# A change to a kernel

A Trainium2 kernel in raw Bass. Each change is traced through the code before it is run; then its result is given, and at the end why.

## The inputs

From the reference program:

~~~python
kernel_name = 'mk_adj_resnorm_d2_adj_r2_614c04'
~~~

The reference program's inputs, by name, type and shape:

~~~text
x: float32 [8, 1024, 128]
adj: float32 [1024, 1024]
L0_gnn_Theta1: float32 [640, 128]
L0_gnn_bias: float32 [128]
L1_gnn_W: float32 [128, 128]
L1_gnn_a_src: float32 [128, 1]
L1_gnn_a_dst: float32 [128, 1]
~~~

## The kernel

This version passes the check below. Parts that the changes do not touch are left out, as marked.

~~~python
from contextlib import ExitStack
import concourse.bass as bass
from concourse import mybir
F32, F32R, BF16, U8 = mybir.dt.float32, mybir.dt.float32r, mybir.dt.bfloat16, mybir.dt.uint8
ALU = mybir.AluOpType
ACT = mybir.ActivationFunctionType
P = 128
B, N, F = 8, 1024, 128
K = N // P
PAIR = 2
GROUPS = B // PAIR
SLOTS = 2 * K
STEPS = PAIR * K
RING = 8
HB, MB = 2, 3
BANK = 512
HW = F + 3
PVW = F + 1
# ... lines 19 to 29 stand in the diff
    def level(self, t, i):
        return (t - self.first) * (self.per * self.unit) + (i + 1) * self.unit
def wait(eng, signal, t, i, up=None):
    level = signal.level(t, i)
    if up is not None:
        if not isinstance(level, int):
            register = eng.alloc_register()
            eng.reg_mov(register, level)
            level = register
        eng.wait_ge(up, 1)
    eng.wait_ge(signal.sem, level)
    if up is not None and not isinstance(level, int):
        eng.free_register(level)
def chebyshev_then_attention(nc, x, xt, adj, adjt, theta, bias, w, wt, a_src, a_dst, ident_in, out):
    with ExitStack() as ctx:
        def sb(name, shape, dt=F32):
            return ctx.enter_context(nc.sbuf_tensor(name, shape, dt))
        def sem(name):
            return ctx.enter_context(nc.semaphore(name))
        a_hi = sb("a_hi", [P, K, N], F32R)
        a_lo = sb("a_lo", [P, K, N], F32R)
        neg = sb("neg", [P, K, N], BF16)
        mask_t = sb("mask_t", [P, K, N], U8)
        y_hi = sb("y_hi", [P, K, PAIR * F], F32R)
        y_lo = sb("y_lo", [P, K, PAIR * F], F32R)
        z_hi = sb("z_hi", [P, K, PAIR * F], F32R)
        z_lo = sb("z_lo", [P, K, PAIR * F], F32R)
        xt_sb = sb("xt_sb", [P, K, PAIR, P])
        xn = sb("xn", [P, PAIR, K, F])
        xres = sb("xres", [P, PAIR, K, F])
# ... lines 60 to 65 stand in the diff
        t0 = sb("t0", [P, F])
        w_aug = sb("w_aug", [P, F + 2])
        ones = sb("ones", [P, P], F32R)
        bias_r = sb("bias_r", [P, PAIR * F], F32R)
        minus_half = sb("minus_half", [P, 2 * K])
        stats1 = sb("stats1", [P, PAIR, 6])
        mv1 = sb("mv1", [P, K, PAIR, 2])
        rstd1 = sb("rstd1", [P, K, PAIR])
        nmr1 = sb("nmr1", [P, K, PAIR])
        stats2 = sb("stats2", [P, PAIR, K, 6])
        mv2 = sb("mv2", [P, PAIR, K, 2])
        rstd2 = sb("rstd2", [P, PAIR, K])
        nmr2 = sb("nmr2", [P, PAIR, K])
        d_col = sb("d_col", [P, PAIR, K])
        d02 = sb("d02", [P, PAIR, K])
        dmax = sb("dmax", [P, K])
        logit = sb("logit", [P, K])
        m_col = sb("m_col", [P, K])
        ab_col = sb("ab_col", [P, PAIR, 2, K])
        rsum = sb("rsum", [P, PAIR, K])
        hop_ps = ctx.enter_context(nc.psum_tensor("hop_ps", [P, HB, BANK], F32))
        misc_ps = ctx.enter_context(nc.psum_tensor("misc_ps", [P, MB, BANK], F32))
        pv_ps = ctx.enter_context(nc.psum_tensor("pv_ps", [P, PV_BANKS, BANK], F32))
        d_row = nc.dram_tensor("d_row", [PAIR, P, K], F32, kind="Internal").ap()
        ab_row = nc.dram_tensor("ab_row", [PAIR, P, 2, K], F32, kind="Internal").ap()
        consts_in, theta_in = sem("consts_in"), sem("theta_in")
        a_in = [sem(f"a_in{k}") for k in range(K)]
        at_in = [sem(f"at_in{k}") for k in range(K)]
        a_hi_done, a_lo_done, neg_done, mask_done = sem("a_hi_done"), sem("a_lo_done"), sem("neg_done"), sem("mask_done")
        theta_done, wa_mm, w_done, half_done, bias_done, dve_setup = (
            sem("theta_done"), sem("wa_mm"), sem("w_done"), sem("half_done"), sem("bias_done"), sem("dve_setup"))
        xt_in = [Signal(sem(f"xt_in{c}"), 1, 0, 16) for c in range(K)]
        x_in = Signal(sem("x_in"), 1, 0, 16)
        y_mm, y_hi_done, y_lo_done = (Signal(sem(s), K, 0) for s in ("y_mm", "y_hi_done", "y_lo_done"))
        hop_mm = Signal(sem("hop_mm"), SLOTS, 0)
# ... lines 101 to 130 stand in the diff
        @block.sync
        def _(sp):
            for k in range(K):
                sp.dma_start(ring[:, k, :], adj[:, k, :]).then_inc(a_in[k], 16)
            for dst, src in ((ident[:], ident_in), (w_aug[:, 0:F], w)):
                sp.dma_start(dst, src).then_inc(consts_in, 16)
            sp.dma_start(xres[:, 1, 0, :], wt).then_inc(consts_in, 16)
            sp.dma_start(xres[:, 1, 1, 0:1], a_src).then_inc(consts_in, 16)
            sp.dma_start(xres[:, 1, 1, 1:2], a_dst).then_inc(consts_in, 16)
            sp.dma_start(xres[0:1, 1, 2, :], bias).then_inc(consts_in, 16)
            sp.dma_start(xres[1:2, 1, 2, :], bias).then_inc(consts_in, 16)
            sp.dma_start(xn[:], x[0]).then_inc(x_in.sem, 16)
            for k in range(K):
                sp.wait_ge(a_hi_done, k + 1)
# ... lines 145 to 177 stand in the diff
            pool.wait_ge(half_done, 1)
            def rstd1_of(t, c):
                wait(pool, mv1_done, t, c, half_done)
                nc.gpsimd.tensor_scalar(rstd1[:, c, :], mv1[:, c, :, 1], EPS, 1.0, ALU.add, ALU.mult)
                nc.gpsimd.tensor_scalar(nmr1[:, c, :], mv1[:, c, :, 0], -1.0, 0.0, ALU.mult, ALU.add).then_inc(eps1_done.sem, 1)
                wait(pool, eps1_done, t, c)
                nc.gpsimd.tensor_tensor(rstd1[:, c, :], rstd1[:, c, :], minus_half[:, 0:PAIR], ALU.pow).then_inc(rstd1_done.sem, 1)
                wait(pool, rstd1_done, t, c)
                nc.gpsimd.tensor_tensor(nmr1[:, c, :], nmr1[:, c, :], rstd1[:, c, :], ALU.mult).then_inc(nmr1_done.sem, 1)
            def norm2_of(t, b):
                wait(pool, mv2_done, t, b, half_done)
                nc.gpsimd.tensor_scalar(rstd2[:, b], mv2[:, b, :, 1], EPS, 1.0, ALU.add, ALU.mult)
                nc.gpsimd.tensor_scalar(nmr2[:, b], mv2[:, b, :, 0], -1.0, 0.0, ALU.mult, ALU.add).then_inc(eps2_done.sem, 1)
                wait(pool, eps2_done, t, b)
                nc.gpsimd.tensor_tensor(rstd2[:, b], rstd2[:, b], minus_half[:, 0:K], ALU.pow).then_inc(rstd2_done.sem, 1)
                wait(pool, rstd2_done, t, b)
# ... lines 194 to 216 stand in the diff
            act.dma_start(xres[:, 0, 0:5, :], theta).then_inc(theta_in, 16)
            for c in range(K):
                act.dma_start(xt_sb[:, c], xt[0][:, c]).then_inc(xt_in[c].sem, 16)
            def split_a_hi(k):
                act.wait_ge(a_in[k], 16)
                nc.scalar.copy(a_hi[:, k, :], ring[:, k, :]).then_inc(a_hi_done, 1)
            for k in range(K // 2):
                split_a_hi(k)
            def copy_y_hi(t, c):
                wait(act, y_mm, t, c)
                if not (isinstance(t, int) and t == 0):
                    wait(act, hop_mm, t - 1, K - 1)
                nc.scalar.copy(y_hi[:, c, :], misc_ps[:, c % MB, 0:PAIR * F]).then_inc(y_hi_done.sem, 1)
            def copy_z_hi(t, c):
                wait(act, hop_mm, t, c)
                if not (isinstance(t, int) and t == 0):
                    wait(act, hop_mm, t - 1, SLOTS - 1)
                nc.scalar.copy(z_hi[:, c, :], hop_ps[:, c % HB, 0:PAIR * F]).then_inc(z_hi_done.sem, 1)
            def normalise0(t, c):
                wait(act, nmr1_done, t, c)
                for b in range(PAIR):
                    last = nc.scalar.activation(xn[:, b, c, :], xn[:, b, c, :], ACT.Identity,
# ... lines 239 to 252 stand in the diff
            def exp(t, s):
                wait(act, z_done, t, s)
                nc.scalar.activation(ring[:, s % RING, :], ring[:, s % RING, :], ACT.Exp).then_inc(exp_done.sem, 1)
            def elu_parts(t, b):
                wait(act, rsum_done, t, b)
                flat = rows_ab[:, b]
                for i in range(K):
                    src = pv_ps[:, i // PV_PER_BANK, (i % PV_PER_BANK) * PVW + 1:(i % PV_PER_BANK + 1) * PVW]
# ... lines 261 to 305 stand in the diff
        @block.tensor
        def _(pe):
            pe.wait_ge(consts_in, 16 * 7)
            nc.tensor.matmul(pv_ps[:, 0, 0:2], xres[:, 1, 0, :], xres[:, 1, 1, 0:2], start=True, stop=True).then_inc(wa_mm, 1)
            pe.wait_ge(theta_done, 3)
            def transpose_x(t, c, layer0):
                wait(pe, xn_done, t - 1, c)
                misc_free(pe, t, K + c, layer0)
                for b in range(PAIR):
                    mm = nc.tensor.transpose(misc_ps[:, (K + c) % MB, b * P:(b + 1) * P], xn[:, b, c, :], ident[:])
# ... lines 316 to 322 stand in the diff
                    mm = nc.tensor.matmul(misc_ps[:, (2 * K + i) % MB, e * 256:e * 256 + F + 2],
                                          ring[:, XT_TILE + b, k * P:(k + 1) * P], w_aug[:], start=True, stop=True)
                mm.then_inc(h_mm.sem, 1)
            def project_y(t, c):
                wait(pe, xt_in[c], t, 0)
                misc_free(pe, t, c, True)
                for b in range(PAIR):
                    mm = nc.tensor.matmul(misc_ps[:, c % MB, b * F:(b + 1) * F], xt_sb[:, c, b, :], t24[:],
                                          start=True, stop=True)
                mm.then_inc(y_mm.sem, 1)
            def hop(t, first, together):
                second = first >= K
                hi, lo = (z_hi, z_lo) if second else (y_hi, y_lo)
                th = t0 if second else t13
                prev = first - HB
                if prev >= K:
                    wait(pe, x1_done, t, prev - K)
                elif prev >= 0:
                    wait(pe, z_lo_done, t, prev)
                elif not (isinstance(t, int) and t == 0):
                    wait(pe, x1_done, t - 1, prev + K)
                for k in range(K):
                    if first % K == 0:
                        wait(pe, z_lo_done if second else y_lo_done, t, k)
                    if isinstance(t, int) and first == 0:
                        pe.wait_ge(a_hi_done, k + 1)
                        pe.wait_ge(a_lo_done, k + 1)
                    for slot in range(first, first + together):
                        c = slot % K
                        dst = hop_ps[:, slot % HB, 0:PAIR * F]
                        for n, (sta, mov) in enumerate(((a_hi, hi), (a_hi, lo), (a_lo, hi))):
                            last = k == K - 1 and n == 2
                            if last:
                                for b in range(PAIR):
                                    nc.tensor.matmul(dst[:, b * F:(b + 1) * F], xt_sb[:, c, b, :], th[:],
                                                     start=False, stop=False)
                                if second:
                                    nc.tensor.matmul(dst, ones[:], bias_r[:], start=False, stop=False)
                            mm = nc.tensor.matmul(dst, sta[:, k, c * P:(c + 1) * P], mov[:, k, :],
# ... lines 362 to 399 stand in the diff
            v = nc.vector
            chain = [0]
            def link(ins):
                chain[0] += 1
                ins.then_inc(dve_setup, 1)
                dve.wait_ge(dve_setup, chain[0])
            dve.wait_ge(theta_in, 16)
            th = xres[:, 0]
            link(v.tensor_tensor(t24[:], th[:, 2, :], th[:, 4, :], ALU.add))
            v.tensor_tensor(t0[:], th[:, 0, :], t24[:], ALU.subtract).then_inc(theta_done, 1)
            v.tensor_tensor(t13[:], th[:, 1, :], th[:, 3, :], ALU.add).then_inc(theta_done, 1)
            dve.wait_ge(theta_done, 2)
            v.tensor_scalar(t24[:], t24[:], 2.0, None, ALU.mult).then_inc(theta_done, 1)
            dve.wait_ge(consts_in, 16 * 7)
            link(v.memset(haug[:, :, :, 0:1], 1.0))
            link(v.memset(xres[:, 1, 3, :], 1.0))
            link(v.tensor_copy(ones[:], xres[:, 1, 3, :]))
            link(v.memset(xres[:, 1, 4, :], 0.0))
            link(v.tensor_copy(bias_r[:, 0:F], xres[:, 1, 4, :]))
            link(v.tensor_copy(bias_r[:, F:2 * F], xres[:, 1, 4, :]))
            two = slice(0, 2)
            link(v.tensor_copy(bias_r[two, 0:F], xres[two, 1, 2, :]))
            link(v.tensor_tensor(xres[two, 1, 3, :], xres[two, 1, 2, :], bias_r[two, 0:F].bitcast(F32), ALU.subtract))
            link(v.tensor_scalar(xres[two, 1, 4, :], bias_r[two, 0:F].bitcast(F32), ident[two, 0:1], None, ALU.mult))
            for b in range(PAIR):
                link(v.scalar_tensor_tensor(bias_r[two, b * F:(b + 1) * F], xres[two, 1, 3, :], ident[two, 1:2],
                                            xres[two, 1, 4, :], ALU.mult, ALU.add))
            def split_a_lo(k):
                dve.wait_ge(a_hi_done, k + 1)
                v.tensor_tensor(a_lo[:, k, :], ring[:, k, :], a_hi[:, k, :].bitcast(F32), ALU.subtract).then_inc(a_lo_done, 1)
            def neg_of(k):
                dve.wait_ge(a_lo_done, k + 1)
                link(v.tensor_scalar(neg[:, k, :], ring[:, k, :], 0.0, MASKED, ALU.is_le, ALU.mult))
                diag = ring[:, k, k * P:(k + 1) * P]
                link(v.tensor_tensor(diag, diag, ident[:], ALU.add))
                v.tensor_scalar(neg[:, k, k * P:(k + 1) * P], diag, 0.0, MASKED, ALU.is_le, ALU.mult).then_inc(neg_done, 1)
            def mask_of(k):
                dve.wait_ge(at_in[k], 16)
                link(v.tensor_scalar(mask_t[:, k, :], ring[:, k, :], 0.0, None, ALU.is_gt))
                diag = ring[:, k, k * P:(k + 1) * P]
                link(v.tensor_tensor(diag, diag, ident[:], ALU.add))
                v.tensor_scalar(mask_t[:, k, k * P:(k + 1) * P], diag, 0.0, None, ALU.is_gt).then_inc(mask_done, 1)
            def sub_y_lo(t, c):
                wait(dve, y_hi_done, t, c)
                v.tensor_tensor(y_lo[:, c, :], misc_ps[:, c % MB, 0:PAIR * F], y_hi[:, c, :].bitcast(F32),
                                ALU.subtract).then_inc(y_lo_done.sem, 1)
            def sub_z_lo(t, c):
                wait(dve, z_hi_done, t, c)
                v.tensor_tensor(z_lo[:, c, :], hop_ps[:, c % HB, 0:PAIR * F], z_hi[:, c, :].bitcast(F32),
                                ALU.subtract).then_inc(z_lo_done.sem, 1)
            def residual0(t, c):
                if c == 0:
                    wait(dve, x_in, t, 0)
                wait(dve, hop_mm, t, K + c)
                v.scalar_tensor_tensor(xn[:, :, c, :], hop_ps[:, c % HB, 0:PAIR * F].rearrange("p (b f) -> p b f", b=PAIR),
                                       0.0, xn[:, :, c, :], ALU.max, ALU.add).then_inc(x1_done.sem, 1)
                wait(dve, x1_done, t, c)
                for b in range(PAIR):
                    last = v.bn_stats(stats1[:, b, :], xn[:, b, c, :])
                last.then_inc(bn1_done.sem, 1)
                wait(dve, bn1_done, t, c, theta_done)
                for b in range(PAIR):
                    last = v.bn_aggr(mv1[:, c, b, :], stats1[:, b, :])
                last.then_inc(mv1_done.sem, 1)
            def d_columns(t, b):
                wait(dve, h_ev, t, (b + 1) * K // 2 - 1)
                v.tensor_copy(d_col[:, b, :], haug[:, b, :, F + 2])
                v.tensor_scalar(d02[:, b, :], haug[:, b, :, F + 2], ALPHA, None, ALU.mult).then_inc(d_ready.sem, 1)
# ... lines 468 to 474 stand in the diff
                wait(dve, max_done, t, b * K + k, theta_done)
            def ab_columns(t, b):
                s = haug[:, b, :, F + 1]
                v.tensor_tensor(logit[:], s, dmax[:], ALU.add).then_inc(logit_done.sem, 1)
                wait(dve, logit_done, t, b)
                v.scalar_tensor_tensor(m_col[:], logit[:], ALPHA, logit[:], ALU.mult, ALU.max).then_inc(m_done.sem, 1)
                wait(dve, m_done, t, b)
                v.tensor_tensor(ab_col[:, b, 0, :], s, m_col[:], ALU.subtract)
                v.scalar_tensor_tensor(ab_col[:, b, 1, :], s, ALPHA, m_col[:], ALU.mult, ALU.subtract).then_inc(ab_ready.sem, 1)
            def exponent(t, s):
                b, k = divmod(s, K)
                if k == 0:
                    wait(dve, ab_in[b], t, 0)
                wait(dve, t2_done, t, s)
                tile = ring[:, s % RING, :].rearrange("p (k q) -> p k q", k=K)
                v.scalar_tensor_tensor(tile, rows_ab[:, b].rearrange("p a n -> p (a n)").rearrange("p (q a k) -> p a k q", a=2, k=K)[:, 0],
                                       haug[:, b, k, F + 2:F + 3], tile, ALU.add, ALU.max).then_inc(z_done.sem, 1)
            def mask_p(t, s):
                wait(dve, exp_done, t, s)
                v.scalar_tensor_tensor(ring[:, s % RING, :], ring[:, s % RING, :], 1.0, mask_t[:, s % K, :],
                                       ALU.min, ALU.mult).then_inc(p_done.sem, 1)
            def row_sums(t, b):
                wait(dve, pv_mm, t, (b + 1) * K - 1)
                for bank in range(PV_BANKS):
                    lo, hi = bank * PV_PER_BANK, min(K, (bank + 1) * PV_PER_BANK)
                    last = v.reciprocal(rsum[:, b, lo:hi], pv_ps[:, bank, 0:(hi - lo - 1) * PVW + 1:PVW])
# ... lines 501 to 514 stand in the diff
                    last = v.bn_aggr(mv2[:, b, k, :], stats2[:, b, k, :])
# ... lines 516 to 556 stand in the diff
    import concourse.bacc as bacc
    from concourse.bass_utils import run_bass_kernel_spmd
    x, adj = np.asarray(inputs["x"]), np.asarray(inputs["adj"])
    theta, w = np.asarray(inputs["L0_gnn_Theta1"]), np.asarray(inputs["L1_gnn_W"])
    blocks = theta.shape[0] // F
    by_block = lambda a: a.reshape(P, K, P, K).transpose(0, 1, 3, 2).reshape(P, K, N)
    laid = {
        "x": x.reshape(GROUPS, PAIR, P, K, F).transpose(0, 2, 1, 3, 4),
        "xt": x.reshape(GROUPS, PAIR, P, K, F).transpose(0, 4, 3, 1, 2),
        "adj": by_block(adj),
        "adjt": by_block(adj.T),
        "theta": theta.reshape(blocks, F, F).transpose(1, 0, 2),
        "bias": np.asarray(inputs["L0_gnn_bias"]).reshape(1, F),
        "w": w,
        "wt": w.T,
        "a_src": np.asarray(inputs["L1_gnn_a_src"]),
        "a_dst": np.asarray(inputs["L1_gnn_a_dst"]),
        "ident_in": np.eye(P, dtype=np.float32),
    }
    laid = {name: np.ascontiguousarray(a) for name, a in laid.items()}
    nc = bacc.Bacc("TRN2", target_bir_lowering=False, num_devices=1)
    aps = {name: nc.dram_tensor(f"in_{name}", a.shape, mybir.dt.from_np(a.dtype), kind="ExternalInput").ap()
           for name, a in laid.items()}
    out = nc.dram_tensor("out_0", [GROUPS, P, PAIR, K, F], F32, kind="ExternalOutput").ap()
# ... lines 581 to 583 left out
    return got.reshape(GROUPS, P, PAIR, K, F).transpose(0, 2, 1, 3, 4).reshape(B, N, F)
~~~

## The check

Each version is built for the chip and then run in the instruction-level simulator with its race detector on. The run must end, and the outputs must be finite and agree with the reference within bounds. A version can fail by a data race, a semaphore race, a deadlock, NaN or inf, wrong values, a read of memory that it has not written, or a refusal by the build. The simulator fills memory that was never written with NaN and refuses most reads of bytes that still belong to an earlier tile.

## Change 1, to the kernel above

~~~diff
--- before.py
+++ after.py
@@ -19,11 +19,14 @@
 PV_PER_BANK = BANK // PVW
 PV_BANKS = -(-K // PV_PER_BANK)
 ALPHA, EPS, MASKED = 0.2, 1e-5, -1e30
-XT_TILE, D_TILE, JUNK_TILE = 3, 5, 7
-MAXES = {1: (0, (0, 1)), 2: (0, (2, 3)), 3: (0, (4, 5)), 4: (0, (6, 7)), 5: (1, (0, 1, 2)), 6: (1, (3, 4, 5)), 7: (1, (6, 7))}
-STEPS_IN = {slot: (2 * (slot - K), 2 * (slot - K) + 1) for slot in range(K, SLOTS)}
-PV_IN = {9: (0, 1), 10: (2, 3), 11: (4, 5), 12: (6, 7), 14: (8, 9, 10), 15: (11, 12, 13), SLOTS: (14, 15)}
-EPI_SLOT = 13
+XT_TILE, D_TILE = 0, 2
+LEFT = 12
+MAXES = {1: (0, (0, 1)), 2: (0, (2, 3)), 3: (0, (4, 5)), 5: (0, (6, 7)), 6: (1, (0, 1, 2)), 7: (1, (3, 4, 5)), 8: (1, (6, 7))}
+STEPS_IN = {8: (0,), 9: (1, 2), 10: (3, 4), 11: (5, 6), 12: (7, 8), 13: (9,), 14: (10,), 15: (11,)}
+PV_IN = {9: (0,), 10: (1, 2), 11: (3, 4), 12: (5, 6), 13: (7,), 15: (8, 9), SLOTS: (10, 11)}
+SUMS_SLOT = 14
+H1_SLOT = 2
+OLD_SUMS_SLOT, OLD_OUT_SLOT = 3, 4
 class Signal:
     def __init__(self, sem, per, first, unit=1):
         self.sem, self.per, self.first, self.unit = sem, per, first, unit
@@ -60,6 +63,7 @@
         haug = sb("haug", [P, PAIR, K, HW])
         rows_ab = sb("rows_ab", [P, PAIR, 2, N])
         ring = sb("ring", [P, RING, N])
+        junk = sb("junk", [P, N], BF16)
         ident = sb("ident", [P, P])
         t24 = sb("t24", [P, F])
         t13 = sb("t13", [P, F])
@@ -101,30 +105,32 @@
         z_hi_done, z_lo_done = (Signal(sem(s), K, 0) for s in ("z_hi_done", "z_lo_done"))
         x1_done, bn1_done, mv1_done, eps1_done, rstd1_done, nmr1_done, xn_done = (
             Signal(sem(s), K, 0) for s in ("x1_done", "bn1_done", "mv1_done", "eps1_done", "rstd1_done", "nmr1_done", "xn_done"))
-        tr_mm, xt_ev, h_mm, h_ev = (Signal(sem(s), K, 1) for s in ("tr_mm", "xt_ev", "h_mm", "h_ev"))
-        xres_in = Signal(sem("xres_in"), PAIR, 1, 16)
-        d_ready, ab_ready = (Signal(sem(s), PAIR, 1) for s in ("d_ready", "ab_ready"))
-        d_out, ab_out = (Signal(sem(s), PAIR, 1, 16) for s in ("d_out", "ab_out"))
-        d_in = [Signal(sem(f"d_in{b}"), 1, 1, 16) for b in range(PAIR)]
-        ab_in = [Signal(sem(f"ab_in{b}"), 1, 1, 16) for b in range(PAIR)]
-        max_done, logit_done, m_done = Signal(sem("max_done"), STEPS, 1), Signal(sem("logit_done"), PAIR, 1), Signal(sem("m_done"), PAIR, 1)
+        tr_mm, xt_ev, h_mm, h_ev = (Signal(sem(s), K, 0) for s in ("tr_mm", "xt_ev", "h_mm", "h_ev"))
+        xres_in = Signal(sem("xres_in"), PAIR, 0, 16)
+        d_ready, ab_ready = (Signal(sem(s), PAIR, 0) for s in ("d_ready", "ab_ready"))
+        d_out, ab_out = (Signal(sem(s), PAIR, 0, 16) for s in ("d_out", "ab_out"))
+        d_in = [Signal(sem(f"d_in{b}"), 1, 0, 16) for b in range(PAIR)]
+        ab_in = [Signal(sem(f"ab_in{b}"), 1, 0, 16) for b in range(PAIR)]
+        max_done, logit_done, m_done = Signal(sem("max_done"), STEPS, 0), Signal(sem("logit_done"), PAIR, 0), Signal(sem("m_done"), PAIR, 0)
         t2_done, z_done, exp_done, p_done, pv_mm = (
-            Signal(sem(s), STEPS, 1) for s in ("t2_done", "z_done", "exp_done", "p_done", "pv_mm"))
+            Signal(sem(s), STEPS, 0) for s in ("t2_done", "z_done", "exp_done", "p_done", "pv_mm"))
         rsum_done, elu_done, w_sum, y_done, bn2_done, mv2_done, eps2_done, rstd2_done, nmr2_done, out_done = (
-            Signal(sem(s), PAIR, 1) for s in
+            Signal(sem(s), PAIR, 0) for s in
             ("rsum_done", "elu_done", "w_sum", "y_done", "bn2_done", "mv2_done", "eps2_done", "rstd2_done", "nmr2_done", "out_done"))
-        out_stored = Signal(sem("out_stored"), PAIR, 1, 16)
+        out_stored = Signal(sem("out_stored"), PAIR, 0, 16)
         def passes(eng, one_pass):
-            one_pass(0, True, False)
-            with eng.Fori(1, GROUPS) as t:
-                one_pass(t, True, True)
-            one_pass(GROUPS, False, True)
+            one_pass(0, True, False, False)
+            one_pass(1, True, True, False)
+            with eng.Fori(2, GROUPS) as t:
+                one_pass(t, True, True, True)
+            one_pass(GROUPS, False, True, True)
+            one_pass(GROUPS + 1, False, False, True)
         def misc_free(eng, t, pos, layer0):
             prev = pos - MB
             if prev >= 2 * K:
-                wait(eng, h_ev, t, prev - 2 * K)
+                wait(eng, h_ev, t - 1, prev - 2 * K)
             elif prev >= K:
-                wait(eng, xt_ev, t, prev - K)
+                wait(eng, xt_ev, t - 1, prev - K)
             elif prev >= 0 and layer0:
                 wait(eng, y_lo_done, t, prev)
         block = ctx.enter_context(nc.Block())
@@ -145,33 +151,42 @@
                 sp.wait_ge(a_lo_done, k + 1)
                 sp.wait_ge(neg_done, k + 1)
                 sp.dma_start(ring[:, k, :], adjt[:, k, :]).then_inc(at_in[k], 16)
-            def one_pass(t, layer0, layer1):
-                if not layer1:
+            def d_to_all(u, b):
+                wait(sp, d_ready, u, b)
+                sp.dma_start(d_row[b], d_col[:, b, :]).then_inc(d_out.sem, 16)
+                wait(sp, d_out, u, b)
+                sp.dma_start(ring[:, D_TILE + b, :],
+                             d_row[b].rearrange("(o p) k -> o (p k)", o=1).broadcast_to([P, N])).then_inc(d_in[b].sem, 16)
+            def ab_to_all(u, b, old):
+                wait(sp, ab_ready, u, b)
+                sp.dma_start(ab_row[b], ab_col[:, b]).then_inc(ab_out.sem, 16)
+                if old:
+                    wait(sp, out_stored, u - 1, b, theta_done)
+                wait(sp, ab_out, u, b)
+                sp.dma_start(rows_ab[:, b].rearrange("p a n -> p (a n)"),
+                             ab_row[b].rearrange("(o p) a k -> o (p a k)", o=1).broadcast_to([P, 2 * N])
+                             ).then_inc(ab_in[b].sem, 16)
+            def x_to_residual(u, b, old):
+                if old:
+                    wait(sp, y_done, u - 1, b, theta_done)
+                wait(sp, xn_done, u, K - 1)
+                sp.dma_start(xres[:, b], xn[:, b]).then_inc(xres_in.sem, 16)
+            def one_pass(t, layer0, new, old):
+                if not new:
                     return
-                for b in range(PAIR):
-                    wait(sp, d_ready, t, b)
-                    sp.dma_start(d_row[b], d_col[:, b, :]).then_inc(d_out.sem, 16)
-                    wait(sp, d_out, t, b)
-                    sp.dma_start(ring[:, D_TILE + b, :],
-                                 d_row[b].rearrange("(o p) k -> o (p k)", o=1).broadcast_to([P, N])).then_inc(d_in[b].sem, 16)
-                def rows_to_all(b):
-                    wait(sp, ab_ready, t, b)
-                    sp.dma_start(ab_row[b], ab_col[:, b]).then_inc(ab_out.sem, 16)
-                    wait(sp, ab_out, t, b)
-                    sp.dma_start(rows_ab[:, b].rearrange("p a n -> p (a n)"),
-                                 ab_row[b].rearrange("(o p) a k -> o (p a k)", o=1).broadcast_to([P, 2 * N])
-                                 ).then_inc(ab_in[b].sem, 16)
-                rows_to_all(0)
-                wait(sp, xn_done, t - 1, K - 1)
-                for b in range(PAIR):
-                    sp.dma_start(xres[:, b], xn[:, b]).then_inc(xres_in.sem, 16)
+                u = t - 1
+                d_to_all(u, 0)
+                x_to_residual(u, 0, old)
+                d_to_all(u, 1)
+                x_to_residual(u, 1, old)
+                ab_to_all(u, 0, old)
                 if layer0:
-                    wait(sp, xres_in, t, PAIR - 1, theta_done)
-                    wait(sp, tr_mm, t, K - 1)
+                    wait(sp, xres_in, u, PAIR - 1, theta_done)
+                    wait(sp, tr_mm, u, K - 1)
                     sp.dma_start(xn[:], x[t]).then_inc(x_in.sem, 16)
-                rows_to_all(1)
-                wait(sp, out_stored, t, PAIR - 1, theta_done)
+                ab_to_all(u, 1, old)
             passes(sp, one_pass)
+            wait(sp, out_stored, GROUPS - 1, PAIR - 1)
         @block.gpsimd
         def _(pool):
             nc.gpsimd.memset(minus_half[:], -0.5).then_inc(half_done, 1)
@@ -194,23 +209,20 @@
                 nc.gpsimd.tensor_tensor(nmr2[:, b], nmr2[:, b], rstd2[:, b], ALU.mult).then_inc(nmr2_done.sem, 1)
                 wait(pool, nmr2_done, t, b, half_done)
                 for k in range(K):
-                    last = nc.gpsimd.tensor_scalar(xres[:, b, k, :], xres[:, b, k, :], rstd2[:, b, k:k + 1], nmr2[:, b, k:k + 1],
+                    y = rows_ab[:, b, 0, k * F:(k + 1) * F]
+                    last = nc.gpsimd.tensor_scalar(y, y, rstd2[:, b, k:k + 1], nmr2[:, b, k:k + 1],
                                                    ALU.mult, ALU.add)
                 last.then_inc(out_done.sem, 1)
-            def store(t, b):
                 wait(pool, out_done, t, b, half_done)
-                pool.dma_start(out[t - 1][:, b], xres[:, b]).then_inc(out_stored.sem, 16)
-            def one_pass(t, layer0, layer1):
-                for slot in range(SLOTS):
-                    if layer0 and slot >= K:
-                        rstd1_of(t, slot - K)
-                    if layer1 and slot == EPI_SLOT + 1:
-                        norm2_of(t, 0)
-                    if layer1 and slot == EPI_SLOT + 2:
-                        store(t, 0)
-                if layer1:
-                    norm2_of(t, 1)
-                    store(t, 1)
+                pool.dma_start(out[t][:, b], rows_ab[:, b, 0, :].rearrange("p (k f) -> p k f", k=K)).then_inc(out_stored.sem, 16)
+            def one_pass(t, layer0, new, old):
+                if old:
+                    norm2_of(t - 2, 1)
+                if layer0:
+                    for c in range(K):
+                        rstd1_of(t, c)
+                if new:
+                    norm2_of(t - 1, 0)
             passes(pool, one_pass)
         @block.scalar
         def _(act):
@@ -239,14 +251,18 @@
                                                 bias=nmr1[:, c, b:b + 1], scale=rstd1[:, c, b:b + 1])
                 last.then_inc(xn_done.sem, 1)
                 act.dma_start(xt_sb[:, c], xt[(t + 1) % GROUPS][:, c]).then_inc(xt_in[c].sem, 16)
-            def second_branch(t, s):
+            def second_branch(t, s, old=True):
                 b, k = divmod(s, K)
                 if k == 0:
                     wait(act, ab_in[b], t, 0)
-                if s == 0:
+                if s == XT_TILE + 1:
+                    wait(act, h_mm, t, K - 1)
+                elif s == D_TILE + 1:
                     wait(act, max_done, t, STEPS - 1)
-                if s >= RING:
+                elif s >= RING:
                     wait(act, pv_mm, t, s - RING)
+                elif s >= LEFT - RING and old:
+                    wait(act, pv_mm, t - 1, s + STEPS - RING)
                 nc.scalar.activation(ring[:, s % RING, :].rearrange("p (k q) -> p k q", k=K),
                                      rows_ab[:, b].rearrange("p a n -> p (a n)").rearrange("p (q a k) -> p a k q", a=2, k=K)[:, 1],
                                      ACT.Identity, bias=d02[:, b, k:k + 1], scale=1.0).then_inc(t2_done.sem, 1)
@@ -261,45 +277,67 @@
                     nc.scalar.activation(flat[:, 0, i * F:(i + 1) * F], src, ACT.Relu, scale=rsum[:, b, i:i + 1])
                     last = nc.scalar.activation(flat[:, 1, i * F:(i + 1) * F], src, ACT.Exp, scale=rsum[:, b, i:i + 1])
                 last.then_inc(elu_done.sem, 1)
-            def one_pass(t, layer0, layer1):
+            def copy_xt(u, c):
+                wait(act, tr_mm, u, c)
+                nc.scalar.copy(ring[:, XT_TILE:XT_TILE + PAIR, c * P:(c + 1) * P],
+                               misc_ps[:, (K + c) % MB, 0:PAIR * P].rearrange("p (b q) -> p b q", b=PAIR)).then_inc(xt_ev.sem, 1)
+            def copy_h(u, i):
+                b, half = divmod(i, K // 2)
+                wait(act, h_mm, u, i)
+                nc.scalar.copy(haug[:, b, 2 * half:2 * half + 2, 1:HW],
+                               misc_ps[:, (2 * K + i) % MB, :].rearrange("p (e n) -> p e n", e=2)[:, :, 0:F + 2]
+                               ).then_inc(h_ev.sem, 1)
+            def one_pass(t, layer0, new, old):
+                u, o = t - 1, t - 2
+                if old:
+                    second_branch(o, 13)
                 if layer0:
-                    for c in range(K):
+                    copy_y_hi(t, 0)
+                    copy_y_hi(t, 1)
+                if old:
+                    exp(o, 12)
+                if layer0:
+                    for c in range(2, K):
                         copy_y_hi(t, c)
-                        if not layer1 and c >= K // 2:
+                        if not new and c >= K // 2:
                             split_a_hi(c)
-                    if not layer1:
+                    if not new:
                         act.wait_ge(wa_mm, 1)
                         nc.scalar.copy(w_aug[:, F:F + 2], pv_ps[:, 0, 0:2]).then_inc(w_done, 1)
-                if layer1:
+                if old:
+                    second_branch(o, 14)
+                if new:
                     for c in range(K):
-                        wait(act, tr_mm, t, c)
-                        nc.scalar.copy(ring[:, XT_TILE:XT_TILE + PAIR, c * P:(c + 1) * P],
-                                       misc_ps[:, (K + c) % MB, 0:PAIR * P].rearrange("p (b q) -> p b q", b=PAIR)
-                                       ).then_inc(xt_ev.sem, 1)
-                    for i in range(K):
-                        b, half = divmod(i, K // 2)
-                        wait(act, h_mm, t, i)
-                        nc.scalar.copy(haug[:, b, 2 * half:2 * half + 2, 1:HW],
-                                       misc_ps[:, (2 * K + i) % MB, :].rearrange("p (e n) -> p e n", e=2)[:, :, 0:F + 2]
-                                       ).then_inc(h_ev.sem, 1)
+                        copy_xt(u, c)
+                if old:
+                    exp(o, 13)
+                if new:
+                    for i in range(K // 2):
+                        copy_h(u, i)
+                if old:
+                    second_branch(o, 15)
+                    exp(o, 14)
+                    exp(o, 15)
                 for slot in range(SLOTS):
-                    if layer1:
-                        if slot == EPI_SLOT:
-                            elu_parts(t, 0)
-                        for s in STEPS_IN.get(slot, []):
-                            if s == 0:
-                                second_branch(t, 0)
-                            if s + 1 < STEPS:
-                                second_branch(t, s + 1)
-                            exp(t, s)
+                    if new and slot == H1_SLOT:
+                        for i in range(K // 2, K):
+                            copy_h(u, i)
                     if layer0 and slot < K:
                         copy_z_hi(t, slot)
+                    if old and slot == OLD_SUMS_SLOT:
+                        elu_parts(o, 1)
+                    if new:
+                        if slot == SUMS_SLOT:
+                            elu_parts(u, 0)
+                        for s in STEPS_IN.get(slot, ()):
+                            if s == 0:
+                                second_branch(u, 0, old)
+                            second_branch(u, s + 1, old)
+                            exp(u, s)
                     if layer0 and slot > K:
                         normalise0(t, slot - K - 1)
                 if layer0:
                     normalise0(t, K - 1)
-                if layer1:
-                    elu_parts(t, 1)
             passes(act, one_pass)
             for c in range(K):
                 wait(act, xt_in[c], GROUPS, 0)
@@ -316,7 +354,7 @@
                 mm.then_inc(tr_mm.sem, 1)
             def project_h(t, i):
                 b, half = divmod(i, K // 2)
-                wait(pe, xt_ev, t, 2 * half + 1)
+                wait(pe, xt_ev, t - 1, 2 * half + 1)
                 misc_free(pe, t, 2 * K + i, True)
                 for e in range(2):
                     k = 2 * half + e
@@ -362,38 +400,49 @@
                                                   start=(k == 0 and n == 0), stop=last)
                         if k == K - 1:
                             mm.then_inc(hop_mm.sem, 1)
-            def pv(t, s):
+            def pv(t, s, old=True):
                 b, k = divmod(s, K)
                 wait(pe, p_done, t, s)
                 if s == K:
                     wait(pe, elu_done, t, 0)
+                if s == 0 and old:
+                    wait(pe, elu_done, t - 1, 1)
                 for i in range(K):
                     bank, at = divmod(i, PV_PER_BANK)
                     mm = nc.tensor.matmul(pv_ps[:, bank, at * PVW:(at + 1) * PVW],
                                           ring[:, s % RING, i * P:(i + 1) * P], haug[:, b, k, 0:PVW],
                                           start=(k == 0 and at == 0), stop=(k == K - 1), skip_group_check=True)
                 mm.then_inc(pv_mm.sem, 1)
-            def one_pass(t, layer0, layer1):
+            def one_pass(t, layer0, new, old):
+                u, o = t - 1, t - 2
                 if layer0:
                     for c in range(K):
                         project_y(t, c)
-                if layer1:
+                if new:
                     pe.wait_ge(w_done, 1)
                     for c in range(K):
                         transpose_x(t, c, layer0)
-                    for i in range(K):
+                    for i in range(K // 2):
                         project_h(t, i)
+                if old:
+                    pv(o, 12)
+                    pv(o, 13)
                 for slot in range(SLOTS):
-                    if layer0 and not layer1 and slot == 0:
+                    if new and slot == H1_SLOT:
+                        for i in range(K // 2, K):
+                            project_h(t, i)
+                    if layer0 and not new and slot == 0:
                         hop(t, 0, HB)
-                    elif layer0 and (layer1 or slot >= HB):
+                    elif layer0 and (new or slot >= HB):
                         hop(t, slot, 1)
-                    if layer1:
-                        for s in PV_IN.get(slot, []):
-                            pv(t, s)
-                if layer1:
+                    if old and slot < 2:
+                        pv(o, 14 + slot)
+                    if new:
+                        for s in PV_IN.get(slot, ()):
+                            pv(u, s, old)
+                if new:
                     for s in PV_IN[SLOTS]:
-                        pv(t, s)
+                        pv(u, s)
             passes(pe, one_pass)
         @block.vector
         def _(dve):
@@ -468,7 +517,7 @@
             def masked_max(t, b, k):
                 if k == 0:
                     wait(dve, d_in[b], t, 0, theta_done)
-                v.tensor_tensor_reduce(ring[:, JUNK_TILE, :].rearrange("p (k q) -> p k q", k=K),
+                v.tensor_tensor_reduce(junk[:].rearrange("p (k q) -> p k q", k=K),
                                        neg[:, k, :].rearrange("p (k q) -> p k q", k=K),
                                        ring[:, D_TILE + b, :].rearrange("p (q k) -> p k q", k=K),
                                        1.0, 4 * MASKED, ALU.add, ALU.max, dmax[:, k:k + 1]).then_inc(max_done.sem, 1)
@@ -501,14 +550,14 @@
                 last.then_inc(rsum_done.sem, 1)
             def residual1(t, b):
                 wait(dve, elu_done, t, b)
-                wait(dve, xres_in, t, PAIR - 1)
-                y = xres[:, b].rearrange("p k f -> p (k f)")
-                v.scalar_tensor_tensor(y, rows_ab[:, b, 1, :], 1.0, y, ALU.min, ALU.add).then_inc(w_sum.sem, 1)
+                wait(dve, xres_in, t, b)
+                x1, relu, e = xres[:, b].rearrange("p k f -> p (k f)"), rows_ab[:, b, 0, :], rows_ab[:, b, 1, :]
+                v.scalar_tensor_tensor(e, e, 1.0, x1, ALU.min, ALU.add).then_inc(w_sum.sem, 1)
                 wait(dve, w_sum, t, b)
-                v.scalar_tensor_tensor(y, rows_ab[:, b, 0, :], -1.0, y, ALU.add, ALU.add).then_inc(y_done.sem, 1)
+                v.scalar_tensor_tensor(relu, relu, -1.0, e, ALU.add, ALU.add).then_inc(y_done.sem, 1)
                 wait(dve, y_done, t, b)
                 for k in range(K):
-                    last = v.bn_stats(stats2[:, b, k, :], xres[:, b, k, :])
+                    last = v.bn_stats(stats2[:, b, k, :], rows_ab[:, b, 0, k * F:(k + 1) * F])
                 last.then_inc(bn2_done.sem, 1)
                 wait(dve, bn2_done, t, b, theta_done)
                 for k in range(K):
@@ -516,41 +565,57 @@
                 last.then_inc(mv2_done.sem, 1)
             for k in range(K // 2):
                 split_a_lo(k)
-            def one_pass(t, layer0, layer1):
+            def one_pass(t, layer0, new, old):
+                u, o = t - 1, t - 2
+                if old:
+                    exponent(o, 12)
                 if layer0:
                     for c in range(K):
                         sub_y_lo(t, c)
-                        if not layer1 and c >= K // 2:
+                        if not new and c >= K // 2:
                             split_a_lo(c)
-                if layer1:
-                    for b in range(PAIR):
-                        d_columns(t, b)
+                if old:
+                    mask_p(o, 12)
+                    exponent(o, 13)
+                if new:
+                    d_columns(u, 0)
+                if old:
+                    mask_p(o, 13)
+                    exponent(o, 14)
+                    mask_p(o, 14)
+                    exponent(o, 15)
                 for slot in range(SLOTS):
                     if layer0 and slot < K:
                         sub_z_lo(t, slot)
-                    if layer0 and not layer1:
+                    if layer0 and not new:
                         (neg_of if slot < K else mask_of)(slot % K)
-                    if layer1:
+                    if old:
+                        if slot == 0:
+                            mask_p(o, 15)
+                        if slot == OLD_SUMS_SLOT:
+                            row_sums(o, 1)
+                        if slot == OLD_OUT_SLOT:
+                            residual1(o, 1)
+                    if new:
+                        if slot == H1_SLOT + 1:
+                            d_columns(u, 1)
                         if slot in MAXES:
                             b, blocks = MAXES[slot]
                             for k in blocks:
-                                masked_max(t, b, k)
+                                masked_max(u, b, k)
                             if blocks[-1] == K - 1:
-                                ab_columns(t, b)
-                        if slot == EPI_SLOT:
-                            row_sums(t, 0)
-                        for s in STEPS_IN.get(slot, []):
-                            exponent(t, s)
+                                ab_columns(u, b)
+                        if slot == SUMS_SLOT:
+                            row_sums(u, 0)
+                        for s in STEPS_IN.get(slot, ()):
+                            exponent(u, s)
                             if s:
-                                mask_p(t, s - 1)
-                        if slot == EPI_SLOT + 1:
-                            residual1(t, 0)
+                                mask_p(u, s - 1)
                     if layer0 and slot >= K:
                         residual0(t, slot - K)
-                if layer1:
-                    mask_p(t, STEPS - 1)
-                    row_sums(t, 1)
-                    residual1(t, 1)
+                if new:
+                    mask_p(u, LEFT - 1)
+                    residual1(u, 0)
             passes(dve, one_pass)
 def kernel(**inputs):
     import numpy as np
~~~

### Trace

1. Hunks in order.
- Constants: XT_TILE moves to 0, D_TILE to 2, JUNK_TILE goes, LEFT=12 is added, and the slot tables change.
- `junk`, a new BF16 [P, N] tensor.
- Layer-1 signals take `first` 0; `passes` gains a third stage; `misc_free` uses t-1.
- SP: new order of `d_to_all`, `x_to_residual`, `ab_to_all`, with waits on `y_done` and `out_stored`.
- Pool: `norm2_of` works in `rows_ab[:, b, 0]` and stores from there.
- ACT: steps 12 to 15 move to the next pass; `copy_xt` and `copy_h` are split out.
- PE: `project_h` is split at slot 2; `pv` gains a wait on `elu_done`.
- DVE: `masked_max` writes `junk`; `residual1` writes `rows_ab` and waits `xres_in` at b.

2. Does `junk` fit? Bytes per partition:
- a_hi and a_lo 65536, neg 16384, mask 8192, the y/z pairs 32768: 122880.
- xt_sb, xn and xres add 24576: 147456. haug 8384, rows_ab 16384, ring 32768: 204992. junk: 207040.
- ident 512, the t tiles 1536, w_aug 520, ones 512, bias_r 1024: 211144.
- The small columns total 1424: 212568.

The Trainium skill's SBUF page leaves 224-16 KiB, about 208 KiB. The sum fits by a few hundred bytes, before a few bytes of alignment. The margin is thin but positive. `junk` is only written, and `dmax` stays F32.

3. Pass indices. GROUPS=4. Passes are 0, 1, then 2 and 3 in the loop, then 4 and 5. u=t-1 covers 0..3 in passes 1..4, and o=t-2 covers 0..3 in passes 2..5. Steps 0..11 run under `new` and 12..15 under `old`. PV_IN holds 0..11; `pv(o, 12)` and `pv(o, 13)` come first, and `14 + slot` gives 14 and 15. Every step appears once, in order, so the levels rise in sequence.

4. Is a ring tile overwritten early? Steps 12..15 occupy tiles 4..7. `copy_xt` writes tiles 0 and 1, last read by pv 8 and 9. It waits `tr_mm`, and TensorE finishes matmuls in order with those pvs ahead. D tiles 2 and 3 are loaded after `d_ready`, hence after `h_ev` and `h_mm`, which follow pv 10 and 11. Step 1 waits `h_mm` 7, step 3 waits `max_done` 15, and steps 4..7 wait pv 12..15 of the old group. Step 2 needs the batch-0 maxes, which precede `ab_ready` and so `ab_in[0]`. In pass 1 the setup masks were read before DVE reached its last residual0, on which ACT's final normalise0 depends. These hand-offs are ordered.

5. Are `haug`, `d02` and PSUM safe? `copy_h` for i=4..7 overwrites `haug[:, 1]`. Its `h_mm` comes at slot 2, after `pv(o, 15)` at slot 1. `d_columns(u, 1)` at slot 3 follows `exponent(o, 15)`, which waited `t2_done` 15, so `d02[:, 1]` is free. `pv(u, 0)` waits `elu_done(o, 1)` and `pv(u, 8)` waits `elu_done(u, 0)`, so pv_ps is drained first. For misc_ps, project_h i=0 has prev=13 and waits `xt_ev(t-1, 5)`; i=3 waits `h_ev(t-1, 0)`. Later banks are covered by the p_done chain through `d_columns(u, 1)`.

6. Can the new order deadlock? In pass 2, SP waits `y_done(o, 1)`, produced at DVE slot 4. That needs `elu_done(o, 1)` from ACT slot 3, which needs row_sums at DVE slot 3 and pv 15 at PE slot 1. None needs the later `ab_to_all`. At slot 14, row_sums(u, 0) needs pv 7 from PE slot 13, whose p_done 7 comes at DVE slot 12. ACT step 8 needs `ab_in[1]`, from `ab_ready` at DVE slot 8. The chain moves forward.

7. Does the `out_stored` wait in `ab_to_all` name a definite store? The signal has per=2 and unit=16. For u=1, b=0, `wait(sp, out_stored, u - 1, b, theta_done)` waits for level 16. Pool issues store(0,0) at the end of `norm2_of(0, 0)` in its pass 1. In pass 2 it runs `norm2_of(0, 1)`, which waits only `mv2_done` and its own compute signals, then issues store(0,1). Both use `.then_inc(out_stored.sem, 16)`. No Pool wait for store(0,0) stands between them.

8. Could SP's wait come before store(0,1) in every order? SP reaches it after `x_to_residual(1, 1, old)`, which waited `y_done(0, 1)` from DVE slot 4, and after `ab_ready(1, 0)` from slot 5. DVE signals mv2_done(0,1) at slot 4, before that `ab_ready`. Pool is therefore free to issue store(0,1) before SP's wait. The Trainium skill's DMA page says a DMA's 16 increments come from engines that finish independently, and that two DMAs in flight on one semaphore can fill each other's count. Level 16 can thus be met by a mixture of both stores, and Pool issue order does not order completions. SP may then overwrite `rows_ab[:, 0]` while store(0,0) still reads it. The replaced wait named `PAIR - 1`, the full 32, where the mixture was harmless. This suspicion stands.

9. Is `xres_in` alike? `residual1(u, 0)` waits level 16(2u+1), while SP issues the b=1 copy without a wait on `xres_in` for the b=0 copy. In passes 1 to 3, SP's wait for `xres_in(u, 1)` precedes `ab_in[1]`, which DVE has seen by step 8, so both copies have landed. In pass 4 layer0 is false and that SP wait is absent: u=3, b=0 waits 112. Between the two copies SP waits for `d_out(u, 1)`, whose DMA it issued after the b=0 copy. `d_out` and `ab_out` are waited before the next DMA on the same semaphore, and `d_in` and `ab_in` are split by b, so those close.

10. Weighing. Space, tile reuse, banks and the forward chain close. The fault met first is the partial-count wait on `out_stored` in pass 2, present structurally in every schedule although wrong bytes need unlucky timing. The resulting data overlap on `rows_ab` depends on that same semaphore, so the forecast is a semaphore race reported at the shared counter.

Verdict before the run: it fails with a semaphore race (chance of passing: 14 in 100).

### Result

The version failed with a semaphore race.

~~~text
SemaphoreRace: Pool (I-434) increments semaphore 181:out_stored from 16 to 32 and is not ordered after SP (I-185)'s wait for it >= 16, which can be met by Pool (I-390) (incremented it to 16) and also by this update: on hardware the wait may pass after either.
~~~

## Trying a fix

Steps 7 and 8 found it: SP's I-185 wait for 16 on 181:out_stored can be met by Pool's I-390 or its unordered I-434. Each batch needs its own store counter. xres_in is split too, with SP waiting for both copies.

~~~diff
--- before.py
+++ after.py
@@ -107,5 +107,5 @@
             Signal(sem(s), K, 0) for s in ("x1_done", "bn1_done", "mv1_done", "eps1_done", "rstd1_done", "nmr1_done", "xn_done"))
         tr_mm, xt_ev, h_mm, h_ev = (Signal(sem(s), K, 0) for s in ("tr_mm", "xt_ev", "h_mm", "h_ev"))
-        xres_in = Signal(sem("xres_in"), PAIR, 0, 16)
+        xres_in = [Signal(sem(f"xres_in{b}"), 1, 0, 16) for b in range(PAIR)]
         d_ready, ab_ready = (Signal(sem(s), PAIR, 0) for s in ("d_ready", "ab_ready"))
         d_out, ab_out = (Signal(sem(s), PAIR, 0, 16) for s in ("d_out", "ab_out"))
@@ -118,5 +118,5 @@
             Signal(sem(s), PAIR, 0) for s in
             ("rsum_done", "elu_done", "w_sum", "y_done", "bn2_done", "mv2_done", "eps2_done", "rstd2_done", "nmr2_done", "out_done"))
-        out_stored = Signal(sem("out_stored"), PAIR, 0, 16)
+        out_stored = [Signal(sem(f"out_stored{b}"), 1, 0, 16) for b in range(PAIR)]
         def passes(eng, one_pass):
             one_pass(0, True, False, False)
@@ -162,5 +162,5 @@
                 sp.dma_start(ab_row[b], ab_col[:, b]).then_inc(ab_out.sem, 16)
                 if old:
-                    wait(sp, out_stored, u - 1, b, theta_done)
+                    wait(sp, out_stored[b], u - 1, 0, theta_done)
                 wait(sp, ab_out, u, b)
                 sp.dma_start(rows_ab[:, b].rearrange("p a n -> p (a n)"),
@@ -171,5 +171,5 @@
                     wait(sp, y_done, u - 1, b, theta_done)
                 wait(sp, xn_done, u, K - 1)
-                sp.dma_start(xres[:, b], xn[:, b]).then_inc(xres_in.sem, 16)
+                sp.dma_start(xres[:, b], xn[:, b]).then_inc(xres_in[b].sem, 16)
             def one_pass(t, layer0, new, old):
                 if not new:
@@ -182,10 +182,12 @@
                 ab_to_all(u, 0, old)
                 if layer0:
-                    wait(sp, xres_in, u, PAIR - 1, theta_done)
+                    for b in range(PAIR):
+                        wait(sp, xres_in[b], u, 0, theta_done)
                     wait(sp, tr_mm, u, K - 1)
                     sp.dma_start(xn[:], x[t]).then_inc(x_in.sem, 16)
                 ab_to_all(u, 1, old)
             passes(sp, one_pass)
-            wait(sp, out_stored, GROUPS - 1, PAIR - 1)
+            for b in range(PAIR):
+                wait(sp, out_stored[b], GROUPS - 1, 0)
         @block.gpsimd
         def _(pool):
@@ -215,5 +217,5 @@
                 last.then_inc(out_done.sem, 1)
                 wait(pool, out_done, t, b, half_done)
-                pool.dma_start(out[t][:, b], rows_ab[:, b, 0, :].rearrange("p (k f) -> p k f", k=K)).then_inc(out_stored.sem, 16)
+                pool.dma_start(out[t][:, b], rows_ab[:, b, 0, :].rearrange("p (k f) -> p k f", k=K)).then_inc(out_stored[b].sem, 16)
             def one_pass(t, layer0, new, old):
                 if old:
@@ -551,5 +553,5 @@
             def residual1(t, b):
                 wait(dve, elu_done, t, b)
-                wait(dve, xres_in, t, b)
+                wait(dve, xres_in[b], t, 0)
                 x1, relu, e = xres[:, b].rearrange("p k f -> p (k f)"), rows_ab[:, b, 0, :], rows_ab[:, b, 1, :]
                 v.scalar_tensor_tensor(e, e, 1.0, x1, ALU.min, ALU.add).then_inc(w_sum.sem, 1)
~~~

Each split counter gains 16 per group. The next store of a batch follows SP's wait through ab_in, elu_done and mv2_done; the next xres copy follows DVE's wait through y_done. SP still waits for both copies before reloading xn, and for both stores at the end. Two more semaphores are needed, SBUF is unchanged, and no new cycle of waits appears. A hidden fault elsewhere in the shifted passes is the main remaining risk. Chance of passing: 86 in 100.

The patched version passed the check.

The patched version passed, so the run confirms that the `out_stored` race is gone and that the split counters bring no deadlock; it was not run on a chip. The patch cures the fault and lets SP reload batch 0's rows while the second store is still in flight. "Each batch needs its own store counter" is too strong: SP waiting for `PAIR - 1`, the full 32, would also do: the two stores could still be in flight together, but the reload of `rows_ab[:, 0]` would then wait for the second store as well. The `xres_in` hunks were not tested alone.

## Why change 1 failed

The Trainium skill's DMA page gives the rule: the 16 increments come from engines that finish independently, so two DMAs in flight can fill each other's count.

A run on a chip could give wrong values. SP could pass on a mixture and reload `rows_ab[:, 0]` while the first store still reads it (not run).

The old kernel shared both counters too, but its SP wait on `out_stored` and its `residual1` wait on `xres_in` named `PAIR - 1`, the full count.

The trace in hindsight. The forecast was right, and steps 7 and 8 decided it; both hold.

Steps 1 and 3 are loose in one place: ACT's `second_branch` for step 12 is issued under `new`, as `second_branch(u, s + 1, old)` with s=11 at slot 15, and only the rest of step 12 runs under `old`. The recounts hold: 212568 bytes of about 208 KiB, a few hundred spare; step 9's 16(2·3+1) = 112.

The message does not reach step 9's `xres_in` wait in pass 4, where the SP wait under `if layer0:` is absent. The patched version splits that counter as well, so its pass does not show whether the check would have reported it. It had no build refusal or deadlock with the same tensors and slot tables, which settles steps 2 and 6 for the build and simulator.

To carry over. When a change turns a wait for the full count of a shared DMA semaphore into a wait for a partial count, check each later DMA on that semaphore that the wait does not count: unless the waiting engine already knows from another wait that the counted DMAs have landed (as in step 9's passes 1 to 3), it must be issued either after the wait has passed or after the DMAs that the wait counts have completed. Do this again for passes where a conditional wait drops out.
